# A change to a kernel

A Trainium2 kernel in Tile. Each change is traced through the code before it is run; then its result is given, and at the end why.

## The inputs

From the reference program:

~~~python
kernel_name = 'mk_adj_resnorm_d4_adj_128_71c0ae'
~~~

The reference program's inputs, by name, type and shape:

~~~text
x: float32 [16, 1024, 128]
adj: int32 [16, 1024, 1024]
L0_gnn_kernel_1: float32 [128, 256]
L0_gnn_bias_1: float32 [256]
L0_gnn_gamma_1: float32 [256]
L0_gnn_beta_1: float32 [256]
L0_gnn_kernel_2: float32 [256, 128]
L0_gnn_bias_2: float32 [128]
L0_gnn_gamma_2: float32 [128]
L0_gnn_beta_2: float32 [128]
L1_gnn_W: float32 [128, 128]
L1_gnn_b_W: float32 [128]
L1_gnn_a1: float32 [128]
L1_gnn_a2: float32 [128]
L1_gnn_b_a: float32 []
L2_gnn_a_0: float32 [128]
L2_gnn_a_1: float32 [128]
L2_gnn_a_2: float32 [128]
L2_gnn_a_3: float32 [128]
L3_gnn_a_0: float32 [128, 1]
L3_gnn_a_1: float32 [128, 1]
L3_gnn_a_2: float32 [128, 1]
L3_gnn_a_3: float32 [128, 1]
~~~

## The kernel

This version passes the check below. Parts that the changes do not touch are left out, as marked.

~~~python
from contextlib import ExitStack
import concourse.bass as bass
import concourse.tile as tile
from concourse import mybir
from concourse.masks import make_identity
from concourse._compat import with_exitstack
F32 = mybir.dt.float32
I32 = mybir.dt.int32
U8 = mybir.dt.uint8
AF = mybir.ActivationFunctionType
ALU = mybir.AluOpType
AX = mybir.AxisListType
PSUM = bass.MemoryType.PSUM
P = 128
BN_EPS = 0.001
LN_EPS = 1e-5
SLOPE = 0.2
NEG0 = -1e30
NEG = -9e15 / SLOPE
V_BIAS1, V_GAMMA1, V_BETA1, V_BIAS2, V_GAMMA2, V_BETA2, V_BW, V_A1, V_A2, V_L2, V_L3 = (
    0, 2, 4, 6, 7, 8, 9, 10, 11, 12, 16)
N_VECS = 20
BF16 = mybir.dt.bfloat16
F8 = mybir.dt.float8e4
U32 = mybir.dt.uint32
# ... lines 26 to 31 stand in the diff
    tc: tile.TileContext,
    x: bass.AP,
    adj: bass.AP,
    adjt: bass.AP,
    k1: bass.AP,
    k2: bass.AP,
    w1: bass.AP,
    vecs: bass.AP,
    b_w: bass.AP,
    b_a: bass.AP,
    out: bass.AP,
):
    nc = tc.nc
    B, N, D = x.shape
    assert D == P and N % 512 == 0
    C = N // P
    H = N // 512
    G = C // 4
    const = ctx.enter_context(tc.tile_pool(name="const", bufs=1))
    state = ctx.enter_context(tc.tile_pool(name="state", bufs=1))
    small = ctx.enter_context(tc.tile_pool(name="small", bufs=4))
    ps_big = ctx.enter_context(tc.tile_pool(name="ps_big", bufs=2, space=PSUM))
    ps_tr = ctx.enter_context(tc.tile_pool(name="ps_tr", bufs=2, space=PSUM))
    ps_acc = ctx.enter_context(tc.tile_pool(name="ps_acc", bufs=2, space=PSUM))
    ident = const.tile([P, P], F32, name="ident")
    make_identity(nc, ident)
    vec = const.tile([P, N_VECS], F32, name="vec")
    nc.sync.dma_start(vec, vecs)
# ... lines 60 to 65 left out
    bw_row = const.tile([P, D], F32, name="bw_row")
    nc.sync.dma_start(bw_row, b_w.to_broadcast([P, D]))
    ba_col = const.tile([P, 1], F32, name="ba_col")
    nc.sync.dma_start(ba_col, b_a.to_broadcast([P, 1]))
    a1_rep = const.tile([P, P], F32, name="a1_rep")
    nc.vector.tensor_copy(a1_rep, vec[:, V_A1:V_A1 + 1].to_broadcast([P, P]))
    neg_half = const.tile([P, C], F32, name="neg_half")
    nc.vector.memset(neg_half, -0.5)
    negm = const.tile([P, B * C], F32, name="negm")
    rsum = const.tile([P, B * C], F32, name="rsum")
    stats1 = const.tile([P, 2, B * H, 6], F32, name="stats1")
    stats2 = const.tile([P, B * H, 6], F32, name="stats2")
    hid = [state.tile([P, N], F32, name=f"hid{b}") for b in range(B)]
    def rsqrt(dst, var, eps, n):
        t = small.tile([P, C], F32, name="rs_t")
        nc.gpsimd.tensor_scalar(t[:, :n], var, eps, 1.0, ALU.add, ALU.mult)
        nc.gpsimd.tensor_tensor(dst, t[:, :n], neg_half[:, :n], ALU.pow)
    def transpose_to(dst, src):
        for g in range(G):
            pt = ps_tr.tile([P, 4, P], F32, name="pt")
            for k in range(4):
                c = 4 * g + k
                nc.tensor.transpose(pt[:, k, :], src[:, c * P:(c + 1) * P], ident)
            nc.scalar.copy(dst[:, 4 * g:4 * g + 4, :], pt)
    def batch_norm_affine(scale, shift, stats, bias, gamma, beta):
        mv = small.tile([P, 2], F32, name="bn_mv")
        nc.vector.bn_aggr(mv, stats)
        rstd = small.tile([P, 1], F32, name="bn_rstd")
        rsqrt(rstd, mv[:, 1:2], BN_EPS, 1)
        nc.vector.tensor_mul(scale, rstd, gamma)
        mean = small.tile([P, 1], F32, name="bn_mean")
        nc.vector.tensor_add(mean, mv[:, 0:1], bias)
        off = small.tile([P, 1], F32, name="bn_off")
        nc.vector.tensor_sub(off, bias, mean)
        nc.vector.scalar_tensor_tensor(shift, off, scale, beta, ALU.mult, ALU.add)
    with tc.tile_pool(name="l0", bufs=3) as l0, tc.tile_pool(name="wn", bufs=2) as wnp:
        def masked_logits(b, c, with_max):
            at = l0.tile([P, N], I32, name="at", bufs=4)
            nc.sync.dma_start(at, adjt[b, c * P:(c + 1) * P, :])
            pen = l0.tile([P, N], F32, name="pen", bufs=2)
            nc.vector.tensor_scalar(pen, at, 0.0, NEG0, ALU.is_equal, ALU.mult)
            lg = l0.tile([P, N], F32, name="lg")
            nc.vector.tensor_tensor(lg, at, pen, ALU.add)
            if with_max is not None:
                nc.vector.tensor_reduce(with_max, lg, AX.X, ALU.max)
            return lg
        for b in range(B):
            xn = l0.tile([P, C, D], F32, name="xn", bufs=2)
            nc.sync.dma_start(xn, x[b].rearrange("(c p) d -> p c d", p=P))
            for h in range(H):
                wn = wnp.tile([P, C, 512], F32, name="wn")
                for q in range(4):
                    c = 4 * h + q
                    col = b * C + c
                    mx = small.tile([P, 1], F32, name="mx")
                    lg = masked_logits(b, c, mx)
                    nc.vector.tensor_scalar(negm[:, col:col + 1], mx, -1.0, None, ALU.mult)
                    sm = small.tile([P, 1], F32, name="sm")
                    nc.scalar.activation(lg, lg, AF.Exp, bias=negm[:, col:col + 1], accum_out=sm)
                    rs = small.tile([P, 1], F32, name="rs")
                    nc.vector.reciprocal(rs, sm)
                    nc.vector.scalar_tensor_tensor(
                        rsum[:, col:col + 1], mx, 0.1 * NEG0, rs, ALU.is_gt, ALU.mult)
                    nc.vector.tensor_scalar(lg, lg, rsum[:, col:col + 1], None, ALU.mult)
                    transpose_to(wn[:, :, q * P:(q + 1) * P], lg)
                pz = ps_acc.tile([P, 512], F32, name="pacc")
                for i in range(C):
                    nc.tensor.matmul(pz, xn[:, i, :], wn[:, i, :], start=(i == 0), stop=(i == C - 1))
                cols = slice(h * 512, (h + 1) * 512)
                nc.vector.tensor_copy(hid[b][:, cols], pz)
                pr = ps_big.tile([P, 2, 512], F32, name="pbig")
                for s in range(2):
                    nc.tensor.matmul(pr[:, s, :], k1_sb[:, s * P:(s + 1) * P], hid[b][:, cols],
                                     start=True, stop=True)
                    nc.vector.bn_stats(stats1[:, s, b * H + h, :], pr[:, s, :])
        scale1 = const.tile([P, 2], F32, name="scale1")
        shift1 = const.tile([P, 2], F32, name="shift1")
        for s in range(2):
            batch_norm_affine(
                scale1[:, s:s + 1], shift1[:, s:s + 1], stats1[:, s].rearrange("p n k -> p (n k)"),
                vec[:, V_BIAS1 + s:V_BIAS1 + s + 1], vec[:, V_GAMMA1 + s:V_GAMMA1 + s + 1],
                vec[:, V_BETA1 + s:V_BETA1 + s + 1])
        for b in range(B):
            rbn = l0.tile([P, 2, N], F32, name="rbn", bufs=2)
            for h in range(H):
                cols = slice(h * 512, (h + 1) * 512)
                pr = ps_big.tile([P, 2, 512], F32, name="pbig")
                for s in range(2):
                    nc.tensor.matmul(pr[:, s, :], k1_sb[:, s * P:(s + 1) * P], hid[b][:, cols],
                                     start=True, stop=True)
                    nc.scalar.activation(rbn[:, s, cols], pr[:, s, :], AF.Identity,
                                         bias=shift1[:, s:s + 1], scale=scale1[:, s:s + 1])
            vn = l0.tile([P, C, D], F32, name="vn", bufs=2)
            for g in range(G):
                pv = ps_tr.tile([P, 4, P], F32, name="pt")
# ... lines 161 to 169 left out
            pp = [ps_acc.tile([P, 512], F32, name="pacc") for _ in range(H)]
# ... lines 171 to 176 left out
            for h in range(H):
                cols = slice(h * 512, (h + 1) * 512)
                nc.scalar.activation(hid[b][:, cols], pp[h], AF.Identity,
                                     bias=vec[:, V_BIAS2:V_BIAS2 + 1])
# ... lines 181 to 187 left out
    loads = ctx.enter_context(tc.tile_pool(name="loads", bufs=2))
    masks = ctx.enter_context(tc.tile_pool(name="masks", bufs=C))
    rows = ctx.enter_context(tc.tile_pool(name="rows", bufs=2))
    work = ctx.enter_context(tc.tile_pool(name="work", bufs=1))
    class Norm:
        def __init__(self):
            self.res = rows.tile([P, C, D], F32, name="res", bufs=1)
            self.mv = small.tile([P, C, 2], F32, name="ln_mv", bufs=2)
        def collect(self, c):
            st = small.tile([P, 6], F32, name="ln_st")
            nc.vector.bn_stats(st, self.res[:, c, :])
            nc.vector.bn_aggr(self.mv[:, c, :], st)
# ... lines 200 to 202 left out
            y = rows.tile([P, C, D], F32, name="xl")
# ... lines 204 to 208 left out
        norm = Norm()
        for g in range(G):
            pt = ps_tr.tile([P, 4, P], F32, name="pt")
# ... lines 212 to 218 left out
    def transposed(xl):
        xt = work.tile([P, N], F32, name="xt")
        transpose_to(xt.rearrange("p (c d) -> p c d", d=P), xl.rearrange("p c d -> p (c d)"))
        return xt
    def attention_layer(b, xin):
        xt = transposed(xin)
        ph = ps_big.tile([P, N], F32, name="pbig")
# ... lines 226 to 229 left out
        nc.scalar.activation(ht, ph, AF.Identity, bias=vec[:, V_BW:V_BW + 1])
        ps1 = ps_big.tile([P, N], F32, name="pbig")
# ... lines 232 to 234 left out
        s1 = work.tile([P, N], F32, name="s1")
        nc.scalar.copy(s1, ps1)
        ps2 = ps_tr.tile([P, 4, P], F32, name="pt")
# ... lines 238 to 242 left out
        hn = work.tile([P, C, D], F32, name="hn")
# ... lines 244 to 247 left out
        po = [ps_acc.tile([P, 512], F32, name="pacc") for _ in range(H)]
        for c in range(C):
            at = loads.tile([P, N], I32, name="adjt", bufs=3)
# ... lines 251 to 258 left out
            sm = small.tile([P, 1], F32, name="sm")
            nc.scalar.activation(e, e, AF.Exp, bias=nm, accum_out=sm)
            rs = small.tile([P, 1], F32, name="rs")
            nc.vector.reciprocal(rs, sm)
            hs = work.tile([P, D], F32, name="hs", bufs=2)
# ... lines 264 to 281 left out
    def relation_layer(xin, ms, v0):
        xt = transposed(xin)
        hw = []
        for k in range(4):
            t = work.tile([P, N], F32, name="hw", bufs=4)
            nc.scalar.mul(t, xt, vec[:, v0 + k:v0 + k + 1])
            hw.append(t)
        norm = Norm()
        def weights(c):
            e = work.tile([P, N], F32, name="e", bufs=3)
            nc.gpsimd.memset(e, NEG)
            for k in range(4):
                ps = ps_big.tile([P, N], F32, name="pbig")
                for h in range(H):
                    cols = slice(h * 512, (h + 1) * 512)
                    nc.tensor.matmul(ps[:, cols], hw[k][:, c * P:(c + 1) * P], xt[:, cols],
                                     start=True, stop=True)
                nc.vector.copy_predicated(e, ms[c][:, k, :], ps)
            nc.vector.scalar_tensor_tensor(e, e, SLOPE, e, ALU.mult, ALU.max)
            nm = small.tile([P, 1], F32, name="nm")
            nc.vector.tensor_reduce(nm, e, AX.X, ALU.max, negate=True)
            sm = small.tile([P, 1], F32, name="sm")
            nc.scalar.activation(e, e, AF.Exp, bias=nm, accum_out=sm)
            rs = small.tile([P, 1], F32, name="rs")
            nc.vector.reciprocal(rs, sm)
            return e, rs
        def combine(c, e, rs):
            et = work.tile([P, C, P], F32, name="et", bufs=2)
            transpose_to(et, e)
            po = ps_acc.tile([P, 512], F32, name="pacc")
            for m in range(C):
                nc.tensor.matmul(po[:, :D], et[:, m, :], xin[:, m, :], start=(m == 0),
                                 stop=(m == C - 1))
            nc.vector.scalar_tensor_tensor(norm.res[:, c, :], po[:, :D], rs, xin[:, c, :],
                                           ALU.mult, ALU.add)
            norm.collect(c)
        last = None
        for c in range(C):
            now = weights(c)
            if last is not None:
                combine(c - 1, *last)
            last = now
        combine(C - 1, *last)
        return norm.apply()
    for b in range(B):
        x0 = loads.tile([P, C, D], F32, name="x0")
        nc.sync.dma_start(x0, x[b].rearrange("(c p) d -> p c d", p=P))
        nc.scalar.activation(hid[b], hid[b], AF.Identity, bias=shift2, scale=scale2)
        xl = residual_of_transposed(hid[b], x0)
        xl = attention_layer(b, xl)
        ms = relation_masks(b)
        xl = relation_layer(xl, ms, V_L2)
        xl = relation_layer(xl, ms, V_L3)
        nc.gpsimd.dma_start(out[b].rearrange("(c p) d -> p c d", p=P), xl)
@with_exitstack
def fast_path(ctx, tc, x, adj, adjt, k1, k2, w1, vecs, b_w, b_a, out, bad):
    nc = tc.nc
    B, N, D = x.shape
    C = N // P
    H = N // 512
    G = C // 4
    const = ctx.enter_context(tc.tile_pool(name="fconst", bufs=1))
    small = ctx.enter_context(tc.tile_pool(name="fsmall", bufs=4))
    dram = ctx.enter_context(tc.tile_pool(name="fdram", bufs=1, space=bass.MemoryType.DRAM))
    ident = const.tile([P, P], F32, name="f_ident")
    make_identity(nc, ident)
    vec = const.tile([P, N_VECS], F32, name="f_vec")
    nc.sync.dma_start(vec, vecs)
# ... lines 350 to 353 left out
    w1a = const.tile([P, D + 1], F32, name="f_w1a")
    nc.sync.dma_start(w1a[:, :D], w1)
    bw_row = const.tile([P, D], F32, name="f_bw_row")
    nc.sync.dma_start(bw_row, b_w.to_broadcast([P, D]))
    ba_col = const.tile([P, 1], F32, name="f_ba_col")
    nc.sync.dma_start(ba_col, b_a.to_broadcast([P, 1]))
    neg_half = const.tile([P, C], F32, name="f_neg_half")
    nc.vector.memset(neg_half, -0.5)
    neg_shift = const.tile([P, 1], F32, name="f_neg_shift")
    nc.vector.memset(neg_shift, -SHIFT)
    sq_bias = const.tile([P, 1], F32, name="f_sq_bias")
    nc.vector.memset(sq_bias, -0.5)
    sums = const.tile([P, 3, B * C], F32, name="f_sums")
    squares = const.tile([P, B, C], F32, name="f_squares")
    people = dram.tile([B, P, N], F32, name="f_people")
    def rsqrt(dst, var, eps, n):
        t = small.tile([P, C], F32, name="f_rs_t")
        nc.gpsimd.tensor_scalar(t[:, :n], var, eps, 1.0, ALU.add, ALU.mult)
        nc.gpsimd.tensor_tensor(dst, t[:, :n], neg_half[:, :n], ALU.pow)
    srow = const.tile([P, B * C], F32, name="f_srow")
# ... lines 374 to 376 left out
    with tc.tile_pool(name="f_l0", bufs=2) as l0, tc.tile_pool(name="f_l0c", bufs=1) as l0c, \
            tc.tile_pool(name="f_l0p", bufs=6, space=PSUM) as l0p:
        K = D + 2
        xss, zss, zfs, yfs = [], [], [], []
        for i in range(2):
            xss.append(l0c.tile([P, C, 3, K], BF16, name=f"f_xs{i}"))
            nc.gpsimd.memset(xss[i][:, :, :, D:], 0.0)
            nc.gpsimd.memset(xss[i][:, :, 0, D:D + 1], 1.0)
            zss.append(l0c.tile([P, C, 3, K], BF16, name=f"f_zs{i}"))
            nc.gpsimd.memset(zss[i][:, :, :, D:], 0.0)
            zfs.append(l0c.tile([P, C, K], F32, name=f"f_zf{i}"))
            nc.gpsimd.memset(zfs[i][:, :, D:], 0.0)
            nc.gpsimd.memset(zfs[i][:, :, D:D + 1], 1.0)
            yfs.append(l0c.tile([P, C, K], F32, name=f"f_yf{i}"))
# ... lines 391 to 395 left out
        def gram(which, t):
            for c in range(C):
                nc.tensor.matmul(pg[:, which * K:(which + 1) * K], t[:, c, :D], t[:, c, :],
                                 start=False, stop=False)
        def split3(dst, src, n):
            rest = l0.tile([P, C, D + 1], F32, name="f_rest")
            nc.scalar.copy(dst[:, :, 0, :n], src)
            nc.vector.tensor_sub(rest[:, :, :n], src, dst[:, :, 0, :n])
            nc.scalar.copy(dst[:, :, 1, :n], rest[:, :, :n])
            nc.vector.tensor_sub(dst[:, :, 2, :n], rest[:, :, :n], dst[:, :, 1, :n])
        def load_adj(src, b, name):
            tiles = []
            for q in range(0, C, 2):
                t = l0.tile([P, 2, N], I32, name=name, bufs=6)
                nc.sync.dma_start(t, src[b, q * P:(q + 2) * P, :].rearrange("(c p) n -> p c n", p=P))
                tiles.append(t)
            return tiles
        def product(dst, tiles, moving):
            for c in range(C):
                pz = l0p.tile([P, 512], F32, name="f_pz")
                for j in range(C):
                    a8 = tiles[j // 2].bitcast(F8)
                    nc.tensor.matmul(
                        pz[:, :3 * K], a8[:, j % 2, c * 512:(c + 1) * 512:4],
                        moving[:, j].rearrange("p k d -> p (k d)"), start=(j == 0), stop=(j == C - 1))
                nc.vector.tensor_reduce(
                    dst[:, c, :D + 1], pz[:, :3 * K].rearrange("p (k d) -> p d k", k=3)[:, :D + 1, :],
                    AX.X, ALU.add)
# ... lines 424 to 427 left out
        def region(b):
            at = load_adj(adj, b, "f_at")
            xs, zs, zf = xss[b % 2], zss[b % 2], zfs[b % 2]
            if b + 1 < B:
                features(b + 1)
            zr = l0.tile([P, C, D + 1], F32, name="f_zr", bufs=1)
            for c in range(C):
                junk = l0.tile([P, N], BF16, name="f_junk", bufs=1)
                nc.scalar.activation(junk, at[c // 2][:, c % 2, :], AF.Square, bias=sq_bias,
                                     accum_out=squares[:, b, c:c + 1])
            product(zr, at, xs)
            cnt = small.tile([P, C], F32, name="f_cnt")
            nc.vector.tensor_scalar(cnt, zr[:, :, D], TINY, None, ALU.max)
            zw = l0.tile([P, C, D + 1], F32, name="f_zw", bufs=1)
            rs = zw[:, :, D]
            nc.vector.reciprocal(rs, cnt)
            rsb = zw[:, :, D:D + 1].to_broadcast([P, C, D])
            nc.vector.tensor_mul(zf[:, :, :D], zr[:, :, :D], rsb)
            nc.vector.tensor_mul(zw[:, :, :D], zf[:, :, :D], rsb)
            split3(zs, zw, D + 1)
            return zf, zs
        def spread(b, zf, zs):
            tiles = load_adj(adjt, b, "f_att")
            yf = yfs[b % 2]
            product(yf, tiles, zs)
            nc.gpsimd.tensor_copy(srow[:, b * C:(b + 1) * C], yf[:, :, D])
            nc.scalar.dma_start(people[b].rearrange("p (c d) -> p c d", d=D), yf[:, :, :D])
            gram(0, zf)
            return yf
        features(0)
        held, yf = None, None
        for b in range(B + 1):
            now = region(b) if b < B else None
            if yf is not None:
                gram(1, yf)
            yf = spread(b - 1, *held) if b else None
            held = now
# ... lines 465 to 473 stand in the diff
        nc.vector.tensor_mul(var, mean, mean)
        nc.vector.tensor_sub(var, square, var)
        rstd = small.tile([P, 1], F32, name="f_bn_rstd")
        rsqrt(rstd, var, BN_EPS, 1)
        nc.vector.tensor_mul(scale, rstd, gamma)
        off = small.tile([P, 1], F32, name="f_bn_off")
        nc.vector.tensor_mul(off, mean, scale)
        nc.vector.tensor_sub(shift, beta, off)
    def on_columns(name, *pairs):
        pt = ps_acc.tile([P, 512], F32, name="f_pacc")
        for i, (lhs, rhs) in enumerate(pairs):
            nc.tensor.matmul(pt[:, 0:1], lhs, rhs, start=(i == 0), stop=(i == len(pairs) - 1))
        dst = small.tile([P, 1], F32, name=name)
        nc.vector.tensor_copy(dst, pt[:, 0:1])
        return dst
    def on_rows(name, col):
        rep = small.tile([P, P], F32, name="f_rep")
        nc.vector.tensor_copy(rep, col.to_broadcast([P, P]))
        pt = ps_acc.tile([P, 512], F32, name="f_pacc")
        nc.tensor.matmul(pt[:, :P], rep, ident, start=True, stop=True)
        dst = const.tile([P, P], F32, name=name)
        nc.scalar.copy(dst, pt[:, :P])
        return dst
    nc.vector.tensor_scalar(grams, grams, total, None, ALU.mult)
    pt1 = ps_acc.tile([P, 512], F32, name="f_pacc")
    nc.tensor.matmul(pt1[:, :2 * D], grams[:, 0, :D], k1_sb, start=True, stop=True)
    kk = const.tile([P, 2 * D], F32, name="f_kk")
    nc.vector.tensor_tensor(kk, pt1[:, :2 * D], k1_sb, ALU.mult)
    k1t = const.tile([P, 2, P], F32, name="f_k1t")
    pk = ps_tr.tile([P, 4, P], F32, name="f_pt")
    for s in range(2):
        nc.tensor.transpose(pk[:, s, :], k1_sb[:, s * P:(s + 1) * P], ident)
    nc.scalar.copy(k1t, pk[:, 0:2, :])
# ... lines 507 to 509 left out
    for s in range(2):
        half = slice(s * P, (s + 1) * P)
        mean = on_columns("f_mean", (k1_sb[:, half], grams[:, 0, D:D + 1]))
        square = on_columns("f_square", (kk[:, half], ones[:, 0:1]))
        affine(scale1[:, s:s + 1], shift1[:, s:s + 1], mean, square,
               vec[:, V_GAMMA1 + s:V_GAMMA1 + s + 1], vec[:, V_BETA1 + s:V_BETA1 + s + 1])
        nc.vector.tensor_scalar(k2s[:, s, :], k2_sb[:, s, :], scale1[:, s:s + 1], None, ALU.mult)
    pm = ps_acc.tile([P, 512], F32, name="f_pacc")
    m = const.tile([P, D], F32, name="f_m")
    for s in range(2):
        nc.tensor.matmul(pm[:, :D], k1t[:, s, :], k2s[:, s, :], start=(s == 0), stop=(s == 1))
    nc.scalar.copy(m, pm[:, :D])
    row = on_columns("f_row", *((k2_sb[:, s, :], shift1[:, s:s + 1]) for s in range(2)))
    s2 = small.tile([P, B * C], F32, name="f_s2", bufs=1)
    ssum = small.tile([P, 2], F32, name="f_ssum")
    nc.vector.tensor_mul(s2, srow, srow)
    nc.vector.tensor_reduce(ssum[:, 0:1], srow, AX.X, ALU.add)
    nc.vector.tensor_reduce(ssum[:, 1:2], s2, AX.X, ALU.add)
    pss = ps_acc.tile([P, 512], F32, name="f_pacc")
    nc.tensor.matmul(pss[:, 0:2], ones, ssum, start=True, stop=True)
    sall = small.tile([P, 2], F32, name="f_sall")
    nc.vector.tensor_scalar(sall, pss[:, 0:2], total, None, ALU.mult)
    pt2 = ps_acc.tile([P, 512], F32, name="f_pacc")
    nc.tensor.matmul(pt2[:, :D], grams[:, 1, :D], m, start=True, stop=True)
    mm = const.tile([P, D], F32, name="f_mm")
    nc.vector.tensor_tensor(mm, pt2[:, :D], m, ALU.mult)
# ... lines 536 to 538 left out
    nc.vector.scalar_tensor_tensor(mean, row, sall[:, 0:1], mean, ALU.mult, ALU.add)
    nc.vector.tensor_scalar(cross, cross, 2.0, None, ALU.mult)
    nc.vector.scalar_tensor_tensor(cross, row, sall[:, 1:2], cross, ALU.mult, ALU.add)
    nc.vector.scalar_tensor_tensor(square, row, cross, square, ALU.mult, ALU.add)
    scale2 = const.tile([P, 1], F32, name="f_scale2")
    shift2 = const.tile([P, 1], F32, name="f_shift2")
    affine(scale2, shift2, mean, square, vec[:, V_GAMMA2:V_GAMMA2 + 1], vec[:, V_BETA2:V_BETA2 + 1])
    nc.vector.tensor_mul(row, row, scale2)
    scale2_rows = on_rows("f_scale2_rows", scale2)
    shift2_rows = on_rows("f_shift2_rows", shift2)
    row_rows = on_rows("f_row_rows", row)
    nc.vector.tensor_mul(m, m, scale2_rows)
    pw = ps_tr.tile([P, 4, P], F32, name="f_pt")
    nc.tensor.transpose(pw[:, 0, :], w1a[:, :D], ident)
    w1t = const.tile([P, P], F32, name="f_w1t")
    nc.scalar.copy(w1t, pw[:, 0, :])
    reps = const.tile([P, 2, P], F32, name="f_reps")
    nc.vector.tensor_copy(reps[:, 0, :], vec[:, V_A1:V_A1 + 1].to_broadcast([P, P]))
    nc.vector.tensor_copy(reps[:, 1, :], vec[:, V_BW:V_BW + 1].to_broadcast([P, P]))
    a12 = const.tile([P, 1], F32, name="f_a12")
    nc.vector.tensor_add(a12, vec[:, V_A1:V_A1 + 1], vec[:, V_A2:V_A2 + 1])
    pa = ps_acc.tile([P, 512], F32, name="f_pacc")
    nc.tensor.matmul(pa[:, 0:P], w1t, reps[:, 0, :], start=True, stop=True)
    wa1_rep = const.tile([P, P], F32, name="f_wa1_rep")
    nc.scalar.copy(wa1_rep, pa[:, 0:P])
    pb = ps_acc.tile([P, 512], F32, name="f_pacc")
    nc.tensor.matmul(pb[:, 0:1], w1t, vec[:, V_A2:V_A2 + 1], start=True, stop=True)
    nc.scalar.copy(w1a[:, D:D + 1], pb[:, 0:1])
    pd = ps_acc.tile([P, 512], F32, name="f_pacc")
    nc.tensor.matmul(pd[:, 0:1], reps[:, 1, :], a12, start=True, stop=True)
# ... lines 569 to 742 stand in the diff
    nc.vector.tensor_scalar(good[:, 0, :], flat, 1 / HIGH, None, ALU.is_ge)
    nc.vector.tensor_scalar(good[:, 1, :], flat, 1 / LOW, None, ALU.is_le)
    binary = const.tile([P, B * C], F32, name="f_binary")
    nc.vector.tensor_scalar(binary, squares.rearrange("p b c -> p (b c)"), 0.25 * N, None, ALU.is_equal)
    worst = const.tile([P, 2], F32, name="f_worst")
    nc.vector.tensor_reduce(worst[:, 0:1], good.rearrange("p k n -> p (k n)"), AX.X, ALU.min)
    nc.vector.tensor_reduce(worst[:, 1:2], binary, AX.X, ALU.min)
# ... lines 750 to 756 stand in the diff
    nc = tc.nc
    args = (x, adj, adjt, k1, k2, w1, vecs, b_w, b_a, out)
    with tc.tile_pool(name="flag", bufs=1) as flag:
        bad = flag.tile([1, 1], I32, name="bad")
        fast_path(tc, *args, bad)
        seen = nc.values_load(bad[0:1, 0:1], min_val=0, max_val=P)
        with tc.If(seen > 0):
            general_path(tc, *args)
def kernel(x, adj, L0_gnn_kernel_1, L0_gnn_bias_1, L0_gnn_gamma_1, L0_gnn_beta_1, L0_gnn_kernel_2,
           L0_gnn_bias_2, L0_gnn_gamma_2, L0_gnn_beta_2, L1_gnn_W, L1_gnn_b_W, L1_gnn_a1, L1_gnn_a2,
           L1_gnn_b_a, L2_gnn_a_0, L2_gnn_a_1, L2_gnn_a_2, L2_gnn_a_3, L3_gnn_a_0, L3_gnn_a_1,
           L3_gnn_a_2, L3_gnn_a_3):
    import numpy as np
    import concourse.bacc as bacc
    from concourse.bass_utils import run_bass_kernel_spmd
    vectors = [L0_gnn_bias_1, L0_gnn_gamma_1, L0_gnn_beta_1, L0_gnn_bias_2, L0_gnn_gamma_2,
               L0_gnn_beta_2, L1_gnn_b_W, L1_gnn_a1, L1_gnn_a2, L2_gnn_a_0, L2_gnn_a_1, L2_gnn_a_2,
               L2_gnn_a_3, L3_gnn_a_0, L3_gnn_a_1, L3_gnn_a_2, L3_gnn_a_3]
    vecs = np.concatenate([np.asarray(v).reshape(-1, P) for v in vectors]).T
    adj = np.asarray(adj)
    laid = {
        "x": np.asarray(x),
        "adj": adj,
        "adjt": adj.swapaxes(1, 2),
# ... lines 781 to 788 left out
    arrays, args = {}, []
    for name, a in laid.items():
        a = np.ascontiguousarray(a)
        arrays[f"in_{name}_dram"] = a
        args.append(nc.dram_tensor(f"in_{name}_dram", a.shape, mybir.dt.from_np(a.dtype),
                                   kind="ExternalInput").ap())
    args.append(nc.dram_tensor("out_0_dram", laid["x"].shape, F32, kind="ExternalOutput").ap())
    with tile.TileContext(nc) as tc:
        kernel_body(tc, *args)
    r = run_bass_kernel_spmd(nc, [arrays], core_ids=[0])
    return r.results[0]["out_0_dram"]
~~~

## The check

Each version is built for the chip and then run in the instruction-level simulator with its race detector on. The run must end, and the outputs must be finite and agree with the reference within bounds. A version can fail by a data race, a semaphore race, a deadlock, NaN or inf, wrong values, a read of memory that it has not written, or a refusal by the build. The simulator fills memory that was never written with NaN and refuses most reads of bytes that still belong to an earlier tile. Tile gives a tile its slot at its first write; tiles of one tag take their slots in the order in which the code first writes them, while other ready work may be reordered; a deadlock over slots is found when the kernel is built.

## Change 1, to the kernel above

~~~diff
--- before.py
+++ after.py
@@ -26,6 +26,90 @@
 TINY = 2.0 ** -9
 SHIFT = 40.0
 LOW, HIGH = 1e-26, 1e36
+ROWS = 5
+LANES = 2
+PE, ACT, DVE, POOL, SP = "PE", "ACT", "DVE", "POOL", "SP"
+class Plan:
+    HOP = 0.15
+    NEAR = 0.3
+    def __init__(self):
+        self.ops, self.classes, self.writer, self.readers = [], {}, {}, {}
+    def tiles(self, cls, tiles):
+        self.classes[cls] = tiles
+    def op(self, batch, engine, cost, fn, reads=(), writes=(), args=(), mods=(), take=None, late=0.0):
+        i = len(self.ops)
+        handle = ("handle", i) if take else None
+        reads = list(reads) + list(args)
+        writes = list(writes) + list(mods) + ([handle] if take else [])
+        deps = set()
+        for k in reads + writes:
+            if k in self.writer:
+                deps.add(self.writer[k])
+        for k in writes:
+            deps.update(self.readers.get(k, ()))
+        for k in reads:
+            self.readers.setdefault(k, []).append(i)
+        for k in writes:
+            self.writer[k] = i
+            self.readers[k] = []
+        deps.discard(i)
+        handles = ([handle] if take else []) + list(args) + list(mods)
+        self.ops.append((batch, engine, cost, fn, deps, take, handles, late))
+        return handle
+    def run(self):
+        n = len(self.ops)
+        users, last = [[] for _ in range(n)], {}
+        for i, op in enumerate(self.ops):
+            for d in op[4]:
+                users[d].append(i)
+            for h in op[6]:
+                last[h] = last.get(h, 0) + 1
+        waits = [len(op[4]) for op in self.ops]
+        ready = [0.0] * n
+        free = {cls: [(0.0, k) for k in range(len(t))] for cls, t in self.classes.items()}
+        where, clock, starts = {}, {}, [0.0] * n
+        pending = {}
+        for i in range(n):
+            if not waits[i]:
+                pending.setdefault(self.ops[i][1], []).append(i)
+        order = []
+        while len(order) < n:
+            best = None
+            for engine, group in pending.items():
+                for i in group:
+                    batch, _, _, _, _, take, _, _ = self.ops[i]
+                    at = max(clock.get(engine, 0.0), ready[i])
+                    if take:
+                        if not free[take]:
+                            continue
+                        at = max(at, min(free[take])[0])
+                    mark = (at // self.NEAR, batch, i)
+                    if best is None or mark < best[0]:
+                        best = (mark, at, i)
+            _, at, i = best
+            batch, engine, cost, _, _, take, handles, late = self.ops[i]
+            pending[engine].remove(i)
+            if take:
+                slot = min(free[take])
+                free[take].remove(slot)
+                where[handles[0]] = (take, slot[1])
+            end = at + cost + late
+            starts[i], clock[engine] = at, at + cost
+            order.append(i)
+            for h in handles:
+                last[h] -= 1
+                if not last[h]:
+                    cls, k = where[h]
+                    free[cls].append((end + self.HOP, k))
+            for u in users[i]:
+                waits[u] -= 1
+                hop = 0.0 if self.ops[u][1] == engine and not late else self.HOP
+                ready[u] = max(ready[u], end + hop)
+                if not waits[u]:
+                    pending.setdefault(self.ops[u][1], []).append(u)
+        for i in sorted(order, key=lambda i: starts[i]):
+            tiles = [self.classes[where[h][0]][where[h][1]] for h in self.ops[i][6]]
+            self.ops[i][3](*tiles)
 @with_exitstack
 def general_path(
     ctx: ExitStack,
@@ -465,9 +549,9 @@
         gram(1, yf)
         nc.tensor.matmul(pg[:, :2 * K], nothing[:, :P], nothing, start=False, stop=True)
         nc.scalar.copy(grams, pg[:, :2 * K].rearrange("p (k d) -> p k d", k=2))
-    ps_big = ctx.enter_context(tc.tile_pool(name="fps_big", bufs=2, space=PSUM))
-    ps_tr = ctx.enter_context(tc.tile_pool(name="fps_tr", bufs=2, space=PSUM))
-    ps_acc = ctx.enter_context(tc.tile_pool(name="fps_acc", bufs=2, space=PSUM))
+    between = ExitStack()
+    ps_tr = between.enter_context(tc.tile_pool(name="fps_tr", bufs=2, space=PSUM))
+    ps_acc = between.enter_context(tc.tile_pool(name="fps_acc", bufs=4, space=PSUM))
     total = 1.0 / (B * N)
     def affine(scale, shift, mean, square, gamma, beta):
         var = small.tile([P, 1], F32, name="f_bn_var")
@@ -569,174 +653,208 @@
     k0 = const.tile([P, 1], F32, name="f_k0")
     nc.vector.tensor_tensor(k0, pd[:, 0:1], ba_col, ALU.add)
     nc.vector.tensor_scalar(k0, k0, -0.8, None, ALU.mult)
-    loads = ctx.enter_context(tc.tile_pool(name="f_loads", bufs=1))
-    rows = ctx.enter_context(tc.tile_pool(name="f_rows", bufs=1))
-    work = ctx.enter_context(tc.tile_pool(name="f_work", bufs=2))
-    mats = ctx.enter_context(tc.tile_pool(name="f_mats", bufs=2 * C))
-    xls = [rows.tile([P, C, D + 1], F32, name=f"f_xl{i}") for i in range(4)]
-    for t in xls:
-        nc.gpsimd.memset(t[:, :, D:D + 1], 1.0)
-    def adj_rows(b, c):
-        at = loads.tile([P, N], I32, name="f_adjt", bufs=5)
-        nc.sync.dma_start(at, adjt[b, c * P:(c + 1) * P, :])
-        return at
-    class Layer:
-        def __init__(self, y):
-            self.y = y
-            self.res = work.tile([P, C, D], F32, name="f_res")
-            self.mv = small.tile([P, C, 2], F32, name="f_ln_mv")
-        def collect(self, c):
+    between.close()
+    ps_big = ctx.enter_context(tc.tile_pool(name="fps_big", bufs=1, space=PSUM))
+    ps_bank = ctx.enter_context(tc.tile_pool(name="fps_bank", bufs=1, space=PSUM))
+    lanes = ctx.enter_context(tc.tile_pool(name="f_lanes", bufs=1))
+    plan = Plan()
+    class Lane:
+        def __init__(self, i):
+            def tile(shape, name):
+                return lanes.tile(shape, F32, name=f"f_{name}_{i}")
+            self.rows = [tile([P, C, D + 1], f"rows{k}") for k in range(2)]
+            for t in self.rows:
+                nc.gpsimd.memset(t[:, :, D:D + 1], 1.0)
+            self.xt = tile([P, N], "xt")
+            self.hw = tile([P, N], "hw")
+            self.hn = tile([P, C, D], "hn")
+            self.e = [tile([P, N], f"e{k}") for k in range(2)]
+            self.mats = [tile([P, N], f"mat{c}") for c in range(C)]
+            self.mv = [tile([P, C, 2], f"mv{k}") for k in range(2)]
+            self.rstd = [tile([P, C], f"rstd{k}") for k in range(2)]
+            self.off = [tile([P, C], f"off{k}") for k in range(2)]
+            self.r = tile([P, C], "r")
+            self.sm = tile([P, C], "sm")
+    lane = [Lane(i) for i in range(LANES)]
+    plan.tiles("row", [lanes.tile([P, N], I32, name=f"f_adjt{i}") for i in range(ROWS)])
+    for cls, n in (("yn", 1), ("x0", 2), ("sr", 1)):
+        plan.tiles(cls, [lanes.tile([P, C, D], F32, name=f"f_{cls}{i}") for i in range(n)])
+    plan.tiles("big", [ps_big.tile([P, N], F32, name=f"f_pbig{i}") for i in range(2)])
+    plan.tiles("bank", [ps_bank.tile([P, 512], F32, name=f"f_pbank{i}") for i in range(4)])
+    def steps(b):
+        ln = lane[b % LANES]
+        def key(*name):
+            return (b % LANES, *name)
+        def keys(name, span):
+            return [key(name, i) for i in span]
+        def op(engine, cost, fn, reads=(), writes=(), **kw):
+            return plan.op(b, engine, cost, fn, reads, writes, **kw)
+        def fours(g):
+            return range(4 * g, 4 * g + 4)
+        def cols(g):
+            return slice(g * 512, (g + 1) * 512)
+        def adj_row(c, after):
+            return op(SP, 1.4, lambda t: nc.sync.dma_start(t, adjt[b, c * P:(c + 1) * P, :]),
+                      after, take="row", late=1.5)
+        def collect(t, v, c):
             st = small.tile([P, 6], F32, name="f_ln_st")
-            nc.vector.bn_stats(st, self.res[:, c, :])
-            nc.vector.bn_aggr(self.mv[:, c, :], st)
-        def norm(self, g):
+            nc.vector.bn_stats(st, t[:, c, :D])
+            nc.vector.bn_aggr(ln.mv[v][:, c, :], st)
+        def norm(v, g):
+            t, mv, rstd, off = ln.rows[v], ln.mv[v], ln.rstd[v], ln.off[v]
             four = slice(4 * g, 4 * g + 4)
-            rstd = small.tile([P, 4], F32, name="f_ln_rstd")
-            rsqrt(rstd, self.mv[:, four, 1], LN_EPS, 4)
-            off = small.tile([P, 4], F32, name="f_ln_off")
-            nc.vector.scalar_tensor_tensor(off, self.mv[:, four, 0], -1.0, rstd, ALU.mult, ALU.mult)
-            for k in range(4):
-                c = 4 * g + k
-                nc.scalar.activation(self.y[:, c, :D], self.res[:, c, :], AF.Identity,
-                                     bias=off[:, k:k + 1], scale=rstd[:, k:k + 1])
-    def transposed(xt, xl, g):
-        pt = ps_tr.tile([P, 4, P], F32, name="f_pt")
-        for k in range(4):
-            nc.tensor.transpose(pt[:, k, :], xl[:, 4 * g + k, :D], ident)
-        nc.scalar.copy(xt[:, g * 512:(g + 1) * 512], pt.rearrange("p k d -> p (k d)"))
-    def first_norm(b, y):
-        x0 = loads.tile([P, C, D], F32, name="f_x0")
-        nc.sync.dma_start(x0, x[b].rearrange("(c p) d -> p c d", p=P))
-        yn = loads.tile([P, C, D], F32, name="f_yn")
-        nc.sync.dma_start(yn, people[b].rearrange("p (c d) -> p c d", d=D))
-        base = loads.tile([P, C, D], F32, name="f_base")
-        nc.gpsimd.tensor_tensor(
-            base, srow[:, b * C:(b + 1) * C][:, :, None].to_broadcast([P, C, D]),
-            row_rows[:, None, :].to_broadcast([P, C, D]), ALU.mult)
-        nc.gpsimd.tensor_tensor(base, base, shift2_rows[:, None, :].to_broadcast([P, C, D]), ALU.add)
-        nc.gpsimd.tensor_tensor(base, base, x0, ALU.add)
-        yt = work.tile([P, N], F32, name="f_xt")
-        layer = Layer(y)
+            def scales():
+                neg = small.tile([P, 4], F32, name="f_ln_neg")
+                nc.gpsimd.tensor_scalar(neg, mv[:, four, 0], -1.0, 1.0, ALU.mult, ALU.mult)
+                rsqrt(rstd[:, four], mv[:, four, 1], LN_EPS, 4)
+                nc.gpsimd.tensor_tensor(off[:, four], neg, rstd[:, four], ALU.mult)
+            op(POOL, 1.9, scales, keys(f"mv{v}", fours(g)), [key(f"scale{v}", g)])
+            def scaled():
+                for c in fours(g):
+                    nc.scalar.activation(t[:, c, :D], t[:, c, :D], AF.Identity,
+                                         bias=off[:, c:c + 1], scale=rstd[:, c:c + 1])
+            op(ACT, 1.7, scaled, [key(f"scale{v}", g)], keys(f"rows{v}", fours(g)))
+        def turn(src, reads, g, **kw):
+            def fn(pt, *rest):
+                for k, c in enumerate(fours(g)):
+                    nc.tensor.transpose(pt[:, k * P:(k + 1) * P], src(c, *rest), ident)
+            return op(PE, 0.6, fn, reads, [key("xt", g)], take="bank", **kw)
+        def rows_turned(v, g):
+            return turn(lambda c: ln.rows[v][:, c, :D], keys(f"rows{v}", fours(g)), g)
+        def copied(pt, g, dst, name, scale=None):
+            def fn(t):
+                if scale is None:
+                    nc.scalar.copy(dst[:, cols(g)], t)
+                else:
+                    nc.scalar.mul(dst[:, cols(g)], t, scale)
+            op(ACT, 0.6, fn, [], [key(name, g)], args=[pt])
+        y = ln.rows[0]
+        yn = op(SP, 1.5, lambda t: nc.sync.dma_start(t, people[b].rearrange("p (c d) -> p c d", d=D)),
+                take="yn", late=2.0)
+        x0 = op(SP, 1.5, lambda t: nc.sync.dma_start(t, x[b].rearrange("(c p) d -> p c d", p=P)),
+                take="x0", late=2.0)
+        sr = op(POOL, 1.9, lambda t: nc.gpsimd.tensor_tensor(
+            t, srow[:, b * C:(b + 1) * C][:, :, None].to_broadcast([P, C, D]),
+            row_rows[:, None, :].to_broadcast([P, C, D]), ALU.mult), take="sr")
+        op(POOL, 2.4, lambda t: nc.gpsimd.tensor_tensor(
+            t, t, shift2_rows[:, None, :].to_broadcast([P, C, D]), ALU.add), mods=[x0])
+        op(POOL, 2.4, lambda t, u: nc.gpsimd.tensor_tensor(u, u, t, ALU.add), args=[sr], mods=[x0])
         for g in range(G):
-            four = slice(4 * g, 4 * g + 4)
-            transposed(yt, yn, g)
-            pt = ps_tr.tile([P, 4, P], F32, name="f_pt")
-            for k in range(4):
-                c = 4 * g + k
-                nc.tensor.matmul(pt[:, k, :], yt[:, c * P:(c + 1) * P], m, start=True, stop=True)
-            nc.vector.tensor_add(layer.res[:, four, :], pt, base[:, four, :])
-            for k in range(4):
-                layer.collect(4 * g + k)
-            layer.norm(g)
-            yield
-    def attention_layer(b, xl, y):
-        xt = work.tile([P, N], F32, name="f_xt")
-        ps1 = ps_big.tile([P, N], F32, name="f_pbig")
+            pt = turn(lambda c, t: t[:, c, :], [], g, args=[yn])
+            copied(pt, g, ln.xt, "xt")
+            def product(t, g=g):
+                for k, c in enumerate(fours(g)):
+                    nc.tensor.matmul(t[:, k * P:(k + 1) * P], ln.xt[:, c * P:(c + 1) * P], m,
+                                     start=True, stop=True)
+            pp = op(PE, 0.9, product, [key("xt", g)], take="bank")
+            def add(t, u, g=g, y=y):
+                four = slice(4 * g, 4 * g + 4)
+                nc.vector.tensor_add(y[:, four, :D], t.rearrange("p (k d) -> p k d", d=D), u[:, four, :])
+                for c in fours(g):
+                    collect(y, 0, c)
+            op(DVE, 2.6, add, [], keys("rows0", fours(g)) + keys("mv0", fours(g)), args=[pp, x0])
+            norm(0, g)
+        xl, y = ln.rows
+        u, u2, hn = ln.e[0], ln.e[1], ln.hn
+        hk = [key("hn", c // 4) for c in range(C)]
         for g in range(G):
-            transposed(xt, xl, g)
-            cols = slice(g * 512, (g + 1) * 512)
-            nc.tensor.matmul(ps1[:, cols], wa1_rep, xt[:, cols], start=True, stop=True)
-        u = work.tile([P, N], F32, name="f_u", bufs=1)
-        nc.scalar.activation(u, ps1, AF.Exp)
-        u2 = work.tile([P, N], F32, name="f_u2", bufs=1)
-        nc.scalar.activation(u2, ps1, AF.Exp, scale=SLOPE)
-        yield
-        hn = work.tile([P, C, D], F32, name="f_hn", bufs=1)
-        r = small.tile([P, C], F32, name="f_r", bufs=2)
+            copied(rows_turned(0, g), g, ln.xt, "xt")
+        def reps(t):
+            for g in range(G):
+                nc.tensor.matmul(t[:, cols(g)], wa1_rep, ln.xt[:, cols(g)], start=True, stop=True)
+        s1 = op(PE, 1.8, reps, keys("xt", range(G)), take="big")
+        op(ACT, 1.05, lambda t: nc.scalar.activation(u, t, AF.Exp), [], [key("e", 0)], args=[s1])
+        op(ACT, 1.05, lambda t: nc.scalar.activation(u2, t, AF.Exp, scale=SLOPE), [], [key("e", 1)],
+           args=[s1])
         for c0 in range(0, C, 3):
             n = min(3, C - c0)
-            ph = ps_tr.tile([P, 4, P], F32, name="f_pt")
-            phv = ph.rearrange("p k d -> p (k d)")[:, :3 * (D + 1)].rearrange("p (k d) -> p k d", k=3)
-            for k in range(n):
-                c = c0 + k
-                nc.tensor.matmul(phv[:, k, :], xt[:, c * P:(c + 1) * P], w1a, start=True, stop=True)
-            nc.vector.tensor_tensor(hn[:, c0:c0 + n, :], phv[:, :n, :D],
-                                    bw_row[:, None, :].to_broadcast([P, n, D]), ALU.add)
-            nc.scalar.activation(r[:, c0:c0 + n], phv[:, :n, D], AF.Exp, bias=k0, scale=-(1 - SLOPE))
-        yield
-        ee = []
-        sm = small.tile([P, C], F32, name="f_sm", bufs=2)
+            def view(t, n=n):
+                return t[:, :3 * (D + 1)].rearrange("p (k d) -> p k d", k=3)[:, :n, :]
+            def heads(t, c0=c0, n=n, view=view):
+                for k in range(n):
+                    nc.tensor.matmul(view(t)[:, k, :], ln.xt[:, (c0 + k) * P:(c0 + k + 1) * P], w1a,
+                                     start=True, stop=True)
+            ph = op(PE, 0.22 * n, heads, keys("xt", range(G)), take="bank")
+            op(ACT, 0.3, lambda t, c0=c0, n=n, view=view: nc.scalar.activation(
+                ln.r[:, c0:c0 + n], view(t)[:, :, D], AF.Exp, bias=k0, scale=-(1 - SLOPE)),
+                [], keys("r", range(c0, c0 + n)), args=[ph])
+            op(DVE, 0.2 * n, lambda t, c0=c0, n=n, view=view: nc.vector.tensor_tensor(
+                hn[:, c0:c0 + n, :], view(t)[:, :, :D],
+                bw_row[:, None, :].to_broadcast([P, n, D]), ALU.add),
+                [], sorted({hk[c0 + k] for k in range(n)}), args=[ph])
         rs = sums[:, 0, b * C:(b + 1) * C]
-        hs = work.tile([P, C, D], F32, name="f_hs", bufs=1)
         for c in range(C):
-            t = work.tile([P, N], F32, name="f_t")
-            nc.vector.scalar_tensor_tensor(t, u2, r[:, c:c + 1], u, ALU.mult, ALU.max)
-            e = mats.tile([P, N], F32, name="f_mat")
-            nc.vector.scalar_tensor_tensor(e, t, 1.0, adj_rows(b, c), ALU.mult, ALU.mult,
-                                           accum_out=sm[:, c:c + 1])
-            ee.append(e)
+            row = adj_row(c, [key("e", 0)] if c < 2 else [key("mat", c - 2)])
+            op(DVE, 1.3, lambda c=c: nc.vector.scalar_tensor_tensor(
+                ln.mats[c], u2, ln.r[:, c:c + 1], u, ALU.mult, ALU.max),
+                [key("e", 0), key("e", 1), key("r", c)], [key("mat", c)])
+            op(DVE, 1.35, lambda t, c=c: nc.vector.scalar_tensor_tensor(
+                ln.mats[c], ln.mats[c], 1.0, t, ALU.mult, ALU.mult, accum_out=ln.sm[:, c:c + 1]),
+                [], [key("mat", c), key("sm", c)], args=[row])
             if c % 4 == 3:
-                four = slice(c - 3, c + 1)
-                nc.vector.reciprocal(rs[:, four], sm[:, four])
-                nc.vector.tensor_mul(hs[:, four, :], hn[:, four, :],
-                                     rs[:, four, None].to_broadcast([P, 4, D]))
-            yield
-        layer = Layer(y)
+                def heads_over_sums(c=c, rs=rs):
+                    four = slice(c - 3, c + 1)
+                    nc.vector.reciprocal(rs[:, four], ln.sm[:, four])
+                    nc.vector.tensor_mul(hn[:, four, :], hn[:, four, :],
+                                         rs[:, four, None].to_broadcast([P, 4, D]))
+                op(DVE, 0.9, heads_over_sums, keys("sm", range(c - 3, c + 1)), [key("hn", c // 4)])
         for c in range(C):
-            po = ps_acc.tile([P, 512], F32, name="f_pacc")
-            for j in range(C):
-                nc.tensor.matmul(po[:, :D], ee[j][:, c * P:(c + 1) * P], hs[:, j, :],
-                                 start=(j == 0), stop=(j == C - 1))
-            nc.vector.scalar_tensor_tensor(layer.res[:, c, :], po[:, :D], 0.0, xl[:, c, :D],
-                                           ALU.max, ALU.add)
-            layer.collect(c)
+            def product(t, c=c):
+                for j in range(C):
+                    nc.tensor.matmul(t[:, :D], ln.mats[j][:, c * P:(c + 1) * P], hn[:, j, :],
+                                     start=(j == 0), stop=(j == C - 1))
+            po = op(PE, 1.75, product, keys("mat", range(C)) + keys("hn", range(G)), take="bank")
+            def add(t, c=c, xl=xl, y=y):
+                nc.vector.scalar_tensor_tensor(y[:, c, :D], t[:, :D], 0.0, xl[:, c, :D],
+                                               ALU.max, ALU.add)
+                collect(y, 1, c)
+            op(DVE, 0.75, add, [key("rows0", c)], [key("rows1", c), key("mv1", c)], args=[po])
             if c % 4 == 3:
-                layer.norm(c // 4)
-            yield
-    def relation_layer(b, which, xl, a, y):
-        xt = work.tile([P, N], F32, name="f_xt")
-        hw = work.tile([P, N], F32, name="f_hw")
-        for g in range(G):
-            transposed(xt, xl, g)
-            nc.scalar.mul(hw[:, g * 512:(g + 1) * 512], xt[:, g * 512:(g + 1) * 512], a)
-        yield
-        pm = []
-        for c in range(C):
-            ps = ps_big.tile([P, N], F32, name="f_pbig")
-            for h in range(H):
-                cols = slice(h * 512, (h + 1) * 512)
-                nc.tensor.matmul(ps[:, cols], hw[:, c * P:(c + 1) * P], xt[:, cols],
-                                 start=True, stop=True)
-            e1 = work.tile([P, N], F32, name="f_t")
-            nc.scalar.activation(e1, ps, AF.Exp, bias=neg_shift)
-            e2 = work.tile([P, N], F32, name="f_e2")
-            nc.scalar.activation(e2, ps, AF.Exp, bias=neg_shift, scale=SLOPE)
-            nc.vector.tensor_max(e1, e1, e2)
-            m_c = mats.tile([P, N], F32, name="f_mat")
-            nc.vector.tensor_mul(m_c, e1, adj_rows(b, c))
-            pm.append(m_c)
-            yield
-        layer = Layer(y)
-        rs = sums[:, which, b * C:(b + 1) * C]
-        for c in range(C):
-            po = ps_acc.tile([P, 512], F32, name="f_pacc")
-            for j in range(C):
-                nc.tensor.matmul(po[:, :D + 1], pm[j][:, c * P:(c + 1) * P], xl[:, j, :],
-                                 start=(j == 0), stop=(j == C - 1))
-            nc.vector.reciprocal(rs[:, c:c + 1], po[:, D:D + 1])
-            nc.vector.scalar_tensor_tensor(layer.res[:, c, :], po[:, :D], rs[:, c:c + 1],
-                                           xl[:, c, :D], ALU.mult, ALU.add)
-            layer.collect(c)
-            if c % 4 == 3:
-                layer.norm(c // 4)
-            yield
-    def batch(b):
-        ya, yb = xls[2 * (b % 2):2 * (b % 2) + 2]
-        yield from first_norm(b, ya)
-        yield from attention_layer(b, ya, yb)
-        yield from relation_layer(b, 1, yb, vec[:, V_L2:V_L2 + 1], ya)
-        yield from relation_layer(b, 2, ya, vec[:, V_L3:V_L3 + 1], yb)
-        nc.gpsimd.dma_start(out[b].rearrange("(c p) d -> p c d", p=P), yb[:, :, :D])
-    half = (2 + 2 + 2 * C + 2 * (1 + 2 * C)) // 2
-    active, started, steps = [], 0, 0
-    while active or started < B:
-        if started < B and steps % half == 0:
-            active.append(batch(started))
-            started += 1
-        for g in list(active):
-            if next(g, g) is g:
-                active.remove(g)
-        steps += 1
+                norm(1, c // 4)
+        for which, a in ((1, vec[:, V_L2:V_L2 + 1]), (2, vec[:, V_L3:V_L3 + 1])):
+            v = which % 2
+            xl, y = ln.rows[v], ln.rows[1 - v]
+            for g in range(G):
+                pt = rows_turned(v, g)
+                copied(pt, g, ln.xt, "xt")
+                copied(pt, g, ln.hw, "hw", a)
+            for c in range(C):
+                e, e2 = ln.mats[c], ln.e[c % 2]
+                row = adj_row(c, [key("xt", 0)] if c < 2 else [key("mat", c - 2)])
+                def scores(t, c=c):
+                    for g in range(G):
+                        nc.tensor.matmul(t[:, cols(g)], ln.hw[:, c * P:(c + 1) * P], ln.xt[:, cols(g)],
+                                         start=True, stop=True)
+                ps = op(PE, 1.75, scores, keys("hw", range(G)) + keys("xt", range(G)), take="big")
+                op(ACT, 1.1, lambda t, e=e: nc.scalar.activation(e, t, AF.Exp, bias=neg_shift),
+                   [], [key("mat", c)], args=[ps])
+                op(ACT, 1.1, lambda t, e2=e2: nc.scalar.activation(
+                    e2, t, AF.Exp, bias=neg_shift, scale=SLOPE), [], [key("e", c % 2)], args=[ps])
+                op(DVE, 1.22, lambda e=e, e2=e2: nc.vector.tensor_max(e, e, e2),
+                   [key("e", c % 2)], [key("mat", c)])
+                op(DVE, 1.22, lambda t, e=e: nc.vector.tensor_mul(e, e, t), [], [key("mat", c)],
+                   args=[row])
+            rs = sums[:, which, b * C:(b + 1) * C]
+            for c in range(C):
+                def product(t, c=c, xl=xl):
+                    for j in range(C):
+                        nc.tensor.matmul(t[:, :D + 1], ln.mats[j][:, c * P:(c + 1) * P], xl[:, j, :],
+                                         start=(j == 0), stop=(j == C - 1))
+                po = op(PE, 1.75, product, keys("mat", range(C)) + keys(f"rows{v}", range(C)), take="bank")
+                def add(t, c=c, xl=xl, y=y, rs=rs, v=v):
+                    nc.vector.reciprocal(rs[:, c:c + 1], t[:, D:D + 1])
+                    nc.vector.scalar_tensor_tensor(y[:, c, :D], t[:, :D], rs[:, c:c + 1], xl[:, c, :D],
+                                                   ALU.mult, ALU.add)
+                    collect(y, 1 - v, c)
+                op(DVE, 1.0, add, [key(f"rows{v}", c)], [key(f"rows{1 - v}", c), key(f"mv{1 - v}", c)],
+                   args=[po])
+                if c % 4 == 3:
+                    norm(1 - v, c // 4)
+        op(SP, 1.5, lambda y=y: nc.sync.dma_start(out[b].rearrange("(c p) d -> p c d", p=P), y[:, :, :D]),
+           keys(f"rows{1 - v}", range(C)), late=2.0)
+    for b in range(B):
+        steps(b)
+    plan.run()
     n = 3 * B * C
     flat = sums.rearrange("p l n -> p (l n)")
     good = const.tile([P, 2, n], F32, name="f_good")
@@ -750,7 +868,7 @@
     both = const.tile([P, 1], F32, name="f_both")
     nc.vector.tensor_mul(both, worst[:, 0:1], worst[:, 1:2])
     nc.vector.tensor_scalar(both, both, -1.0, 1.0, ALU.mult, ALU.add)
-    pf = ps_acc.tile([P, 512], F32, name="f_pacc")
+    pf = plan.classes["bank"][0]
     nc.tensor.matmul(pf[0:1, 0:1], both, ones[:, 0:1], start=True, stop=True)
     nc.vector.tensor_copy(bad, pf[0:1, 0:1])
 def kernel_body(tc, x, adj, adjt, k1, k2, w1, vecs, b_w, b_a, out):
~~~

### Trace

1. The hunks in order.
   - Hunk 1 adds `ROWS = 5`, `LANES = 2`, engine labels and the class `Plan`. It touches no memory; it decides the emission order.
   - Hunk 2 puts `ps_tr` (2) and `ps_acc` (2 to 4) in an `ExitStack` called `between` and removes the early `ps_big`.
   - Hunk 3 closes `between`, opens `fps_big`, `fps_bank` and `f_lanes`, all bufs=1 with distinct names, and replaces the generators by `steps(b)` and `plan.run()`. The index sets are xt, hw, hn, e, mat, mv, scale, r, sm and rows per lane `b % 2`.
   - Hunk 4 takes `pf` from `plan.classes["bank"][0]`.

2. PSUM. The removed `f_pbig` pool used bufs=2 beside 2+2 single banks. With N=1024 (C=8, H=G=2), `[P, N]` F32 is two banks, so the old total was 4+2+2=8. While `between` is open the total is 2+4=6. After the close it is 2 tiles of 2 banks plus 4 of one bank, which is 8. Any use of `ps_tr` or `ps_acc` after the close? The last printed one is `pd`, read by `nc.vector.tensor_tensor(k0, pd[:, 0:1], ba_col, ALU.add)` before `between.close()`, and `pf` no longer uses the pool. Closed.

3. SBUF growth. One lane holds rows 2·4128, xt, hw and hn 3·4096, e 2·4096 and mats 8·4096, which is 61504 bytes plus about 320 small. Two lanes make 123648. Rows 20480, yn 4096, x0 8192 and sr 4096 bring it to 160512. The removed pools held 20480+12288 (loads), 16512 (xls), 57344 (work) and 65536 (mats), or 172160. The new total is smaller.

4. Does `Plan` emit producers before consumers? `deps` holds the last writer of every read or written key and the readers of every written key. A dependent gets `ready[u] = max(ready[u], end + hop)`, and every cost is positive, so its start is strictly later. The final `sorted(..., key=starts)` keeps the order. Closed for keys.

5. Slot reuse inside a class. A slot is freed at `end + HOP` of the user popped last, which need not start last. Example: `ph` is read by ACT (0.3) and DVE (0.2·n). New candidates never have `at` below the current `at`, so the popped buckets `at // 0.3` do not fall. An earlier-popped user therefore starts less than 0.3 after the last-popped one. The next taker starts at least 0.3+0.15=0.45 after that one, so all users are emitted before the taker. Tile then derives the semaphores from that order.

6. Callback arguments. `tiles` follows `[handle] + args + mods`. For `lambda t, u: ...(u, u, t, ALU.add)` with `args=[sr], mods=[x0]`, t=sr and u=x0, so x0 += sr. `turn` gets pt and then yn. `add(t, u)` gets pp and x0. Late binding: c, n, view, e, e2, xl, y, rs and v are default arguments where a loop rebinds them; `norm`, `copied`, `adj_row` and `turn` bind by parameter. `hn`, `u` and `u2` are assigned once in `steps`. The final output uses `y=y` with v=0, so rows[1] with keys `rows1`, which the which=2 layer wrote.

7. Keys against the data, lane 0, one batch.
   - First norm: `add` writes rows0 and mv0; `scales` reads mv0 and writes scale0; `scaled` reads scale0 and rewrites rows0 in place. A later `scales` waits for `scaled` as a reader.
   - xt: `turn` claims `key("xt", g)`, then `copied` writes it, and pp, reps, heads and scores read it.
   - Attention, c=0: op 1 reads e0, e1, r0 and writes mat0; op 2 rewrites mat0 and writes sm0. At c=3 the sums over 0..3 scale hn group 0. Heads for c0=3 touch groups 0 and 1, and both keys are listed.
   - Relation, c=7: ACT writes mat7 and e1, max reads e1, and mul uses the row. Products read all mats and rows{v}; `add` writes rows{1-v}.
   - Batch 2 reuses lane 0: its rows0 write waits for batch 0's readers of rows0.
   No read lacks its key. `sums` is sliced per batch and read after `plan.run()`.

8. Who writes the ones column? `nc.gpsimd.memset(t[:, :, D:D + 1], 1.0)` in `Lane.__init__` comes before any plan op, and every later write stops at `:D`. `xl[:, j, :]` with 129 columns is then fully written.

9. Can `run` end with `best = None`, all pending ops wanting a slot? Relation scores take `big`; their consumers wait at most for max(c-2), which needs no new slot, and lower c is picked first. Rows: c waits for mat c-2, so only a few per lane are held. Heads and attention products write keys whose readers are finished. One hold remains: batch b+2's `pp` takes a bank once xt is free, after batch b's last scores, but its `add` must wait for all batch b products in the third layer, which also need banks. Each lane can hold G=2 of 4 banks that way. A stall needs both lanes in this state with products left in the older batch.

10. Do these windows overlap? Ties go to the lower batch. A relation layer costs batch 0 about 19.5 on DVE and 17.6 on ACT for weights, both won by batch 0, so batch 1 trails by about a phase. Batch 0's eight products take about 14 on PE, also with priority, while batch 1 is still doing weights. The single yn slot adds 1.5+2.0 before batch 3's `turn`, after batch 2's turns. Batch 2 starts when batch 0 ends, batch 1 keeps priority and finishes, and the stagger repeats. With one lane holding 2 banks, 2 remain. No stall shows, though this is an estimate and not a full run of the planner.

11. Tile-level deadlock. All plan tiles are bufs=1 with distinct names, so they are never rotated. Rotating ones are `f_ln_st`, `f_ln_neg` and `f_rs_t`, each consumed inside its own callback. No cycle.

12. Engine rules. The new Pool ops use mv, neg, rstd, off, x0 and sr, all SBUF; the Trainium skill page on PSUM forbids GpSimd there and none occurs. Pool-to-Pool reads stay on the same partitions. In-place `scalar_tensor_tensor` and `tensor_mul` have identical out and in0 patterns, so each element is read before it is written. The int32 in1 is the same operand as before.

13. PSUM sharing. `ph` is read by ACT and DVE in one bank; the Trainium skill's PSUM page calls that a collision if simultaneous, but both go through one Tile tensor, whose bank-level dependencies serialize them. Four transposes or four start/stop matmuls in a bank are finished groups, so clearing bits loses nothing. Heads at 3·129=387 columns fit 512.

14. `people` is a DRAM tile, its write tracked before the yn load. Output goes out on SP with a plain fp32 copy, legal there. `pf` on bank 0 follows its last plan readers by tile history.

15. Weighing. No missing key, illegal operand or space fault was found. The riskiest new access is batch b+2's write of rows0 and its held banks; the value side closes by `deps.update(self.readers.get(k, ()))`, and the bank side rests on the stagger. The forecast is a pass, with a small residue on a planner stall at build.

Verdict before the run: it passes the check (chance of passing: 84 in 100).

### Result

The version passed the check.

## Why change 1 passed

A near version read memory that it had not written, or went out of bounds:

~~~text
RuntimeError: Attempt to read data for sbuf tensor f_sums_90 (id: 17) accessed memory that's partially uninitialized
~~~

From that version to this one:

~~~diff
--- before.py
+++ after.py
@@ -793,5 +793,5 @@
                 [], [key("mat", c), key("sm", c)], args=[row])
             if c % 4 == 3:
-                def heads_over_sums(c=c):
+                def heads_over_sums(c=c, rs=rs):
                     four = slice(c - 3, c + 1)
                     nc.vector.reciprocal(rs[:, four], ln.sm[:, four])
~~~

The easiest place to break is late binding. Nothing passed to `op` runs until `plan.run()`, after every `steps(b)` has returned. Inside `steps`, `rs` is first `sums[:, 0, b * C:(b + 1) * C]` and is then rebound by `rs = sums[:, which, b * C:(b + 1) * C]` for which = 1 and 2. The passing line `def heads_over_sums(c=c, rs=rs):` fixes the layer 0 slice when the function is defined.

The near version had only `c=c`. Its callback would look up `rs` at run time and find the slice of layer 2. The reciprocals of `ln.sm` would then go into `sums[:, 2, ...]` and be read back from there by the same callback. The scaling of `hn` would keep its value, but no line would ever write `sums[:, 0, ...]`. The later `good` comparisons read all of it through `flat = sums.rearrange("p l n -> p (l n)")`. That fits "partially uninitialized" for `f_sums_90`. The message names the tensor but not the reading instruction, so the `flat` read is the likely one.

The deciding rule is Python's closure binding, seen in the code; the message supplies the refusal of unwritten bytes. The relation layers' `add` carries `rs=rs` as well. The near version on a chip: not run.

The trace in hindsight. The forecast was right. Step 6 decided it: it lists rs among the names that are "default arguments where a loop rebinds them", though it never says what an unbound rs would leave unwritten.

Step 9 is false in "their consumers wait at most for max(c-2)": the Exp that writes `ln.mats[c]` also waits for the previous products that read that mat. Scores need both groups of `hw` and `xt`, which already need those products, so no stall follows.

The SBUF and PSUM sums in steps 2 and 3 recount correctly for N=1024. Step 10 is an estimate of the planner's timing. The result settles its doubt: the planner and the build both finished. No second fault was named.

To carry over. When inline code becomes callbacks run after the building function returns, check each free name that is rebound later in that function, and check that every slice of a result buffer read at the end still has a writer.
